# A change to a kernel

A Trainium2 kernel in raw Bass. Each change is traced through the code before it is run; then its result is given, and at the end why.

## The inputs

From the reference program:

~~~python
kernel_name = 'mk_seq_postln_d2_jaxref_r8_070d94'
~~~

The reference program's inputs, by name, type and shape:

~~~text
L0_attn_x: float32 [1, 2048, 128]
L0_attn_Wq: float32 [128, 1024]
L0_attn_Wk: float32 [128, 1024]
L0_attn_Wv: float32 [128, 1024]
L0_attn_Wo: float32 [1024, 128]
L0_attn_bo: float32 [128]
L0_ffn_W1: float32 [512, 128]
L0_ffn_b1: float32 [512]
L0_ffn_W2: float32 [128, 512]
L0_ffn_b2: float32 [128]
L1_attn_qkv_w: float32 [192, 128]
L1_attn_qkv_alpha: float32 [192, 1]
L1_attn_bias_q: float32 [1, 16, 1, 1]
L1_attn_bias_k: float32 [1, 16, 1, 1]
L1_attn_q_alpha: float32 [1, 16, 1, 1]
L1_attn_q_zp: float32 [1, 16, 1, 1]
L1_attn_k_alpha: float32 [1, 16, 1, 1]
L1_attn_k_zp: float32 [1, 16, 1, 1]
L1_attn_v_alpha: float32 [1, 16, 1, 1]
L1_attn_v_zp: float32 [1, 16, 1, 1]
L1_attn_attn_alpha: float32 [1, 16, 1, 1]
L1_attn_attn_zp: float32 [1, 16, 1, 1]
L1_attn_proj_w: float32 [128, 64]
L1_attn_proj_b: float32 [128]
L1_attn_proj_alpha: float32 [128, 1]
L1_ffn_Wg: float32 [128, 16]
L1_ffn_bg: float32 [16]
L1_ffn_W1: float32 [16, 128, 512]
L1_ffn_b1: float32 [16, 512]
L1_ffn_W2: float32 [16, 512, 128]
L1_ffn_b2: float32 [16, 128]
~~~

## The kernel

This version passes the check below. Parts that the changes do not touch are left out, as marked.

~~~python
from contextlib import ExitStack
import numpy as np
import concourse.bass as bass
from concourse import mybir
F32 = mybir.dt.float32
F16 = mybir.dt.float16
BF16 = mybir.dt.bfloat16
I32 = mybir.dt.int32
U32 = mybir.dt.uint32
ALU = mybir.AluOpType
ACT = mybir.ActivationFunctionType
AX = mybir.AxisListType.X
P = 128
S = 2048
D = 128
TILES = S // P
HEADS = 16
HD = 64
PAIRS = HEADS // 2
GROUPS = TILES // 4
RAW_MASK = -8e9
# ... lines 22 to 111 stand in the diff
            return kept.enter_context(nc.sbuf_tensor(name, shape, dt))
        def sb(name, shape, dt=F32):
            return ctx.enter_context(nc.sbuf_tensor(name, shape, dt))
        self.psum = kept.enter_context(nc.psum_tensor("psum", [P, 8, 512], F32))
        self.x = keep("x", [P, TILES, D])
        self.heads_out = keep("heads_out", [P, TILES, HEADS * HD])
        self.ident = keep("ident", [P, P])
        self.ident16 = keep("ident16", [P, P], F16)
        self.wo = keep("wo", [P, PAIRS, D])
        self.ffn_w1 = keep("ffn_w1", [P, 4, D])
        self.ffn_w2 = keep("ffn_w2", [P, 4 * D])
# ... lines 123 to 153 stand in the diff
    x_loaded = sem("x_loaded")
    cast, moved = sem("cast"), sem("moved")
    with nc.Block() as block:
        @block.sync
        def _(sp):
            sp.dma_start(m.x[:], ins["L0_attn_x"].rearrange("a (t p) d -> p (a t) d", p=P)).then_inc(x_loaded, 16)
            for t, n in enumerate(("L0_attn_Wk", "L0_attn_Wq", "L0_attn_Wv")):
                sp.dma_start(wraw[t], ins[n]).then_inc(loaded, 16)
            sp.dma_start(m.wo[:], ins["L0_attn_Wo"].rearrange("(a p) n -> p a n", p=P)).then_inc(early, 16)
            sp.dma_start(m.ffn_w1[:], ins["L0_ffn_W1"].rearrange("(a p) n -> p a n", p=P)).then_inc(early, 16)
            sp.dma_start(m.ffn_w2[:], ins["L0_ffn_W2"]).then_inc(early, 16)
            with nc.allow_non_contiguous_dma("one small vector, once"):
                sp.dma_start(m.ffn_b1[:], ins["L0_ffn_b1"].rearrange("(a p) -> p a", p=P)).then_inc(early, 16)
        @block.gpsimd
        def _(pool):
            pool.memset(m.ident[:], 0.0).then_inc(consts, 1)
            pool.memset(m.mask_ik[:], 0.0).then_inc(consts, 1)
            pool.memset(m.mask_ki[:], 0.0).then_inc(consts, 1)
            pool.wait_ge(consts, 3)
            pool.affine_select(out=m.ident[:], in_=m.ident[:], compare_op=ALU.not_equal, fill=1.0,
                               base=0, pattern=[[-1, P]], channel_multiplier=1).then_inc(consts, 1)
            pool.affine_select(out=m.mask_ik[:], in_=m.mask_ik[:], compare_op=ALU.is_ge, fill=RAW_MASK,
                               base=0, pattern=[[-1, P]], channel_multiplier=1).then_inc(consts, 1)
            pool.affine_select(out=m.mask_ki[:], in_=m.mask_ki[:], compare_op=ALU.is_ge, fill=RAW_MASK,
                               base=0, pattern=[[1, P]], channel_multiplier=-1).then_inc(consts, 1)
# ... lines 179 to 188 stand in the diff
            pe.wait_ge(x_loaded, 16)
            for b in range(4):
# ... lines 191 to 491 stand in the diff
FT = FF // P
Q1 = 64
H1 = 4
SCALE1 = H1 ** -0.5
EXPERTS = 16
CAP = S // EXPERTS
ROW = D + 1
YE = 4
SLOTS = 8
G = 512
PARAMS = ["L1_attn_bias_q", "L1_attn_bias_k", "L1_attn_q_alpha", "L1_attn_k_alpha", "L1_attn_v_alpha",
          "L1_attn_q_zp", "L1_attn_k_zp", "L1_attn_v_zp", "L1_attn_attn_alpha", "L1_attn_attn_zp"]
BQ, BK, QA, KA, VA, QZ, KZ, VZ, AA, AZ = range(10)
class Chain:
    def __init__(self, engine, sem, base=0):
        self.engine, self.sem, self.base, self.count = engine, sem, base, 0
    def mark(self, instruction):
        instruction.then_inc(self.sem, 1)
        self.count += 1
    def wait(self):
        self.engine.wait_ge(self.sem, self.base + self.count)
# ... lines 513 to 515 left out
def moments(dve, c, stats, mv):
    c.mark(dve.tensor_tensor(mv[:, :, 0:2], stats[:, :, 1:3], stats[:, :, 4:6], ALU.add))
    c.step(dve.tensor_tensor(mv[:, :, 2:3], stats[:, :, 1:2], stats[:, :, 4:5], ALU.subtract))
    c.step(dve.scalar_tensor_tensor(mv[:, :, 3:4], mv[:, :, 2:3], 0.25, mv[:, :, 2:3], ALU.mult, ALU.mult))
    c.mark(dve.tensor_scalar(mv[:, :, 0:1], mv[:, :, 0:1], 0.5, None, ALU.mult))
    c.step(dve.scalar_tensor_tensor(mv[:, :, 1:2], mv[:, :, 1:2], 1.0 / D, mv[:, :, 3:4], ALU.mult, ALU.add))
class Tail:
    def __init__(self, nc, m, ctx):
        def sb(name, shape, dt=F32):
            return ctx.enter_context(nc.sbuf_tensor(name, shape, dt))
        self.nc = nc
        self.ew1 = sb("ew1", [P, SLOTS, FF])
        self.ew2 = sb("ew2", [P, SLOTS, FT, D])
        self.eb2 = sb("eb2", [P, EXPERTS, D])
        self.x2 = sb("x2", [P, TILES, D])
        self.stats = sb("e_stats", [P, TILES, 6])
        self.mv = sb("e_mv", [P, TILES, 4])
        self.var = sb("e_var", [P, TILES])
        self.dev = sb("e_dev", [P, TILES])
        self.rstd = sb("e_rstd", [P, TILES])
        self.shift = sb("e_shift", [P, TILES])
        self.wg = sb("e_wg", [P, EXPERTS])
        self.x2t = sb("x2t", [P, 2, S], F16)
        self.wkq1 = sb("wkq1", [P, 3 * Q1], F16)
        self.ext = sb("ext", [P, 2, GROUPS])
        self.ext1 = sb("ext1", [P, 2])
        self.row = sb("row", [1, 10, HEADS])
        self.aw_row = sb("aw_row", [1, 3 * Q1])
        self.bad = sb("bad", [1, 1], I32)
        self.y1 = m.x
        self.free = m.heads_out[:].rearrange("p t n -> p (t n)")
        self.x3t = self.free[:, 3 * S:4 * S]
        self.x3 = self.free[:, 5 * S:5 * S + TILES * ROW].rearrange("p (a n) -> p a n", n=ROW)
        self.ones = sb("ones", [P, P])
        self.bo_b = sb("bo_b", [P, D])
        self.b2_b = sb("b2_b", [P, D])
        self.pb_b = sb("pb_b", [P, D])
        self.bg_b = sb("bg_b", [P, EXPERTS])
        self.pw = sb("pw", [P, Q1])
        self.pa = sb("pa", [P, 1])
    def scope(self, ctx):
        self.sb = lambda name, shape, dt=F32: ctx.enter_context(self.nc.sbuf_tensor(name, shape, dt))
# ... lines 558 to 562 left out
def layer0_rest(nc, m, t, ins, early, sem):
    sb = t.sb
# ... lines 565 to 600 left out
    loaded = sem("r_loaded")
# ... lines 602 to 614 left out
    def pair(name):
# ... lines 616 to 630 left out
    with nc.Block() as block:
        @block.sync
        def _(sp):
# ... lines 634 to 653 left out
        def _(pe):
            def turn_o(g, j):
                b = (g * 8 + j) % 3
                for a in range(4):
                    col = ((j % 2) * 4 + a) * P
# ... lines 659 to 661 left out
            def project(g, j):
# ... lines 663 to 671 left out
                hi, lo = ot_hi[(n - 1) % 3], ot_lo[(n - 1) % 3]
# ... lines 673 to 692 left out
            def range_product(g):
# ... lines 694 to 696 left out
                tok = slice(g * G, (g + 1) * G)
# ... lines 698 to 735 left out
            def step(g):
                ffn, norm, projection = g >= 0, g + 1 < GROUPS, g + 2 < GROUPS
                def half(j):
# ... lines 739 to 776 left out
        def _(act):
# ... lines 778 to 791 left out
            def place_x(g, n):
                dst = x1t[g % 2][:] if n == 0 else t.x2t[:, :, g * G:(g + 1) * G]
# ... lines 794 to 805 left out
            def step(g):
                ffn, norm, projection = g >= 0, g + 1 < GROUPS, g + 2 < GROUPS
                def half(j):
# ... lines 809 to 842 left out
        def _(dve):
# ... lines 844 to 920 left out
        def _(pool):
            pool.sem_inc(y_read, 1)
            pool.wait_ge(scale_made, 1)
            count = 0
# ... lines 925 to 939 left out
            def step_of(g):
                ffn, projection = g >= 0, g + 2 < GROUPS
                def half(j):
# ... lines 943 to 959 left out
class Front:
    def __init__(self, m, t, sem, name):
        self.m, self.t = m, t
        self.asked, self.dev_done = sem(f"{name}_asked"), sem(f"{name}_dev_done")
        self.scale_ready = sem(f"{name}_scale_ready")
        self.x3_ready = sem(f"{name}_x3_ready")
        self.x3_turned, self.x3_placed = sem(f"{name}_x3_turned"), sem(f"{name}_x3_placed")
# ... lines 967 to 970 left out
    def scale(self, dve, c):
# ... lines 972 to 1003 left out
def attention1_check(nc, m, t, sem):
    front = Front(m, t, sem, "c_front")
    sb = t.sb
# ... lines 1007 to 1012 left out
    t.rows_in = nc.dram_tensor("expert_rows", (S, ROW), F32, kind="Internal").ap()
    t.rows_out = nc.dram_tensor("expert_out", (S, D), F32, kind="Internal").ap()
    full, chain, asked, expd = (sem("c_full"), sem("c_chain"), sem("c_asked"), sem("c_exp"))
    with nc.Block() as block:
        @block.tensor
        def _(pe):
# ... lines 1019 to 1023 left out
        def _(dve):
# ... lines 1025 to 1062 left out
        def _(pool):
# ... lines 1064 to 1069 left out
        def _(sp):
# ... lines 1071 to 1075 left out
        def _(act):
# ... lines 1077 to 1079 left out
def attention1_general(nc, m, t, sem):
    sb = t.sb
    qt = t.free[0:Q1, 0:3 * S].rearrange("p (a n) -> p a n", n=S)
    vn = sb("g_vn", [P, TILES, Q1])
    rows = sb("g_rows", [1, 15, Q1])
# ... lines 1085 to 1095 left out
    at = t.free[:, 4 * S:5 * S]
# ... lines 1097 to 1108 left out
    with nc.Block() as block:
        @block.gpsimd
        def _(pool):
# ... lines 1112 to 1121 left out
        def _(pe):
            taken = pe.value_load(t.bad[0:1, 0:1], min_val=0, max_val=1)
            with pe.If(taken):
# ... lines 1125 to 1130 left out
                for k in range(3):
                    if k:
                        pe.wait_ge(dve_done, 12 + 6 * k)
                    for c in range(4):
                        o = m.psum[0:Q1, c, :]
                        w = t.wkq1[:, k * Q1:(k + 1) * Q1]
                        tok = slice(c * G, (c + 1) * G)
# ... lines 1138 to 1173 left out
        def _(act):
# ... lines 1175 to 1182 left out
        def _(dve):
            taken = dve.value_load(t.bad[0:1, 0:1], min_val=0, max_val=1)
            with dve.If(taken):
                c = Chain(dve, dve_done)
                def spread(x):
                    return x.unsqueeze(3).broadcast_to([1, x.shape[1], HEADS, H1])
# ... lines 1189 to 1204 left out
                for k in range(3):
                    assert c.count == 12 + 6 * k
                    x = qt[:, k, :]
                    col = lambda n: cols[:, n + k:n + k + 1]
# ... lines 1209 to 1266 left out
def experts(nc, m, t, ins, out, sem):
    sb = t.sb
    r = sb("e_r", [P, TILES, D])
    x3, stats, mv, var, dev, rstd, shift = t.x3, t.stats, t.mv, t.var, t.dev, t.rstd, t.shift
# ... lines 1271 to 1273 left out
    top = sb("e_top", [P, TILES, 8])
# ... lines 1275 to 1284 left out
    slot = sb("e_slot", [P, TILES])
# ... lines 1286 to 1292 left out
    back = t.free[:, S:2 * S].rearrange("p (a n) -> p a n", n=D)
# ... lines 1294 to 1297 left out
    loaded = sem("e_loaded")
    consts = sem("e_consts")
    chain = sem("e_chain")
    last_scale = sem("e_last_scale")
    lm_ready, exp_done = sem("e_lm_ready"), sem("e_exp_done")
# ... lines 1303 to 1500 left out
def build(nc, ins, out):
    with ExitStack() as kept:
        def sem(name):
            return kept.enter_context(nc.semaphore(name))
        with ExitStack() as ctx:
            m = Memory(nc, kept, ctx)
            early = sem("early")
# ... lines 1508 to 1529 left out
~~~

## The check

Each version is built for the chip and then run in the instruction-level simulator with its race detector on. The run must end, and the outputs must be finite and agree with the reference within bounds. A version can fail by a data race, a semaphore race, a deadlock, NaN or inf, wrong values, a read of memory that it has not written, or a refusal by the build. The simulator fills memory that was never written with NaN and refuses most reads of bytes that still belong to an earlier tile. The race detector takes semaphore waits and drains, with what follows from them, as order. Queue order serves between TensorE's matmuls and transposes, except in the row-tile case below; on another engine it does not order a compute instruction's write after an earlier compute instruction's read, whatever the distance. It also counts as data races, when nothing orders them, two engines on one PSUM bank and 32-partition quadrant, reads included; two matmuls from different row tiles of one tiling mode into one bank and quadrant; and two Pool instructions in which different Q7 cores both read or both write the same 16 partitions, the cores being counted from each operand's start partition. A wait on an engine's compute instruction covers its earlier compute instructions. Most reads of SBUF or PSUM bytes last written under another tensor's name are refused, padding included.

## Change 1, to the kernel above

~~~diff
--- before.py
+++ after.py
@@ -22,90 +22,80 @@
 EXP_SCALE = 1.0 / 8.0
 VW = 2 * HD + 1
 VSTRIDE = VW + 1
-ACC = 256
-RING = 4
-LEAD = 2
+ACC = HD + 2
+BUFS = 3
+HI_RING = 4
+LOW_RING = 3
+PROB_RING = 3
+LEAD = 34
+KQ_DMAS = 6
 class Unit:
-    def __init__(self, group, pair):
-        self.group = group
-        first = 2 * pair
-        self.first = pair == 0
-        self.last = pair == 2 * group + 1
-        r = [max(0, j - 4 * group) for j in (first, first + 1)]
+    def __init__(self, index):
+        self.index = index
+        self.head, within = divmod(index, UNITS_OF_HEAD)
+        self.pair, self.side = divmod(self.head, 2)
+        self.slot = self.head % 3
+        self.group, key_pair = SHAPES[within]
+        self.first = key_pair == 0
+        self.last = key_pair == 2 * self.group + 1
+        self.turn = self.head * GROUPS + self.group
+        first = 2 * key_pair
+        r = [max(0, j - 4 * self.group) for j in (first, first + 1)]
         second = 512 if r[0] == 0 else (4 - r[0]) * P
         self.keys = [(first, r[0], 0), (first + 1, r[1], second)]
         self.width = second + (4 - r[1]) * P
-UNITS = [Unit(g, p) for g in range(GROUPS) for p in range(2 * g + 2)]
+SHAPES = [(g, k) for g in range(GROUPS) for k in range(2 * g + 2)]
+UNITS_OF_HEAD = len(SHAPES)
+UNITS = [Unit(i) for i in range(HEADS * UNITS_OF_HEAD)]
 NU = len(UNITS)
-BODY = 2 * NU
-def max_jobs(group):
-    return [("max", group, r, c) for c in range(group + 1) for r in range(4)]
+PAIR_UNITS = 2 * UNITS_OF_HEAD
+class Job:
+    def __init__(self, kind, pair, group=0, blocks=()):
+        self.kind, self.pair, self.group, self.blocks = kind, pair, group, blocks
+        self.first = self.last = False
+def max_jobs(pair, g):
+    jobs = [Job("max", pair, g, [(r, c, 0, 512)]) for c in range(g) for r in range(4)]
+    jobs.append(Job("max", pair, g, [(3, g, 0, 4 * P)]))
+    jobs.append(Job("max", pair, g, [(0, g, 0, P), (2, g, P, 3 * P)]))
+    jobs.append(Job("max", pair, g, [(1, g, 0, 2 * P)]))
+    jobs[0].first = jobs[-1].last = True
+    return jobs
+def pair_jobs(pair):
+    kq = [Job("kq", pair, c) for c in range(4)]
+    v = [Job("v", pair, c) for c in range(2)]
+    shift = [Job("shift", pair, g) for g in range(GROUPS)]
+    top = [max_jobs(pair, g) for g in range(GROUPS)]
+    if pair == 0:
+        return [kq[0:2] + top[0] + kq[2:3] + shift[0:1] + top[1] + kq[3:4] + shift[1:2] + v[0:1],
+                top[2] + v[1:2] + shift[2:3], top[3] + shift[3:4]]
+    return (kq[0:1] + top[0] + kq[1:2] + shift[0:1] + top[1] + kq[2:3] + shift[1:2] + top[2] + kq[3:4]
+            + shift[2:3] + v + top[3] + shift[3:4])
 def job_plan():
-    plan = [[] for _ in range(NU)]
-    def put(step, ahead, jobs):
-        plan[step] += [(ahead, j) for j in jobs]
-    m0, m1, m2, m3 = max_jobs(0), max_jobs(1), max_jobs(2), max_jobs(3)
-    put(0, 1, [("kq", 0)])
-    put(0, 0, m3[0:1])
-    put(1, 0, m3[1:3] + [("shift", 2)])
-    put(2, 1, [("kq", 1)])
-    put(2, 0, m3[3:5])
-    put(3, 0, m3[5:7])
-    put(4, 1, [("kq", 2)])
-    put(4, 0, m3[7:9])
-    put(5, 0, m3[9:11])
-    put(6, 1, [("kq", 3)])
-    put(6, 0, m3[11:13])
-    put(7, 0, m3[13:16])
-    put(9, 0, [("shift", 3)])
-    put(9, 1, [("v", 0)])
-    put(10, 1, [("v", 1)] + m0[0:2])
-    put(11, 1, m0[2:4] + m1[0:1])
-    put(12, 1, m1[1:4])
-    put(13, 1, [("shift", 0)] + m1[4:6])
-    put(14, 1, m1[6:8] + m2[0:1])
-    put(15, 1, m2[1:3])
-    put(16, 1, [("shift", 1)] + m2[3:5])
-    put(17, 1, m2[5:7])
-    put(18, 1, m2[7:10])
-    put(19, 1, m2[10:12])
+    plan = {i: [] for i in range(-1, NU)}
+    plan[-1], early, late = pair_jobs(0)
+    for jobs, begin, steps in ((early, 0, 4), (late, 4, 6)):
+        for k, job in enumerate(jobs):
+            plan[begin + k * steps // len(jobs)].append(job)
+    for pair in range(1, PAIRS):
+        jobs = pair_jobs(pair)
+        begin = pair * PAIR_UNITS - LEAD
+        for k, job in enumerate(jobs):
+            plan[begin + k * PAIR_UNITS // len(jobs)].append(job)
     return plan
 PLAN = job_plan()
-LAST_KQ = [(1, ("kq", 3)) in step for step in PLAN].index(True)
-FIRST_JOBS = [what for step in PLAN for ahead, what in step if ahead]
-JOBS_PER_TRIP = 2 * sum(len(p) for p in PLAN)
-assert JOBS_PER_TRIP % 2 == 0
-class Job:
-    def __init__(self, index, trip, head, what):
-        self.bank = index % 2
-        self.before = index // 2 + (0 if trip is None else trip * (JOBS_PER_TRIP // 2))
-        self.head = head
-        self.side = head % 2
-        self.kind = what[0]
-        self.what = what
-        self.trip = trip
-    def heads_done(self):
-        return self.head if self.trip is None else self.trip * 2 + self.head
-    def shifts_done(self, group):
-        return self.heads_done() * GROUPS + group
-def jobs_of(trip, step):
-    if step is None:
-        return [Job(i, None, 0, w) for i, w in enumerate(FIRST_JOBS)]
-    at = len(FIRST_JOBS)
-    for s in range(step):
-        at += len(PLAN[s % NU])
-    return [Job(at + i, trip, step // NU + ahead, w) for i, (ahead, w) in enumerate(PLAN[step % NU])]
-def shift_job(trip, head, group):
-    if trip is None:
-        return [j for j in jobs_of(None, None) if j.what == ("shift", group)][0], 0
-    if group < 2 and head == 0:
-        steps, head, back = range(NU, BODY), 2, JOBS_PER_TRIP // 2
-    else:
-        steps, back = range(BODY), 0
-    for s in steps:
-        for j in jobs_of(trip, s):
-            if j.what == ("shift", group) and j.head == head:
-                return j, back
+def place_all():
+    order = list(PLAN[-1]) + UNITS[0:2]
+    for i in range(NU):
+        order += PLAN[i]
+        if i + 2 < NU:
+            order.append(UNITS[i + 2])
+    for n, what in enumerate(order):
+        what.buf, what.turns = n % BUFS, n // BUFS
+    halved = [what for what in order if isinstance(what, Job) and what.kind in ("kq", "v")]
+    for n, job in enumerate(halved):
+        job.place = n
+    return {(job.pair, job.group): job for job in halved if job.kind == "kq"}
+KQ = place_all()
 class Memory:
     def __init__(self, nc, kept, ctx):
         def keep(name, shape, dt=F32):
@@ -123,31 +113,27 @@
         self.ffn_b1 = keep("ffn_b1", [P, 4])
         self.xt_hi = sb("xt_hi", [P, S], F16)
         self.xt_lo = sb("xt_lo", [P, S], F16)
-        self.wkq_hi = sb("wkq_hi", [P, HEADS + 1, 2 * HD], F16)
-        self.wkq_lo = sb("wkq_lo", [P, HEADS + 1, 2 * HD], F16)
-        self.wv_hi = sb("wv_hi", [P, (HEADS + 1) * HD], F16)
-        self.wv_lo = sb("wv_lo", [P, (HEADS + 1) * HD], F16)
+        self.w_hi = sb("w_hi", [P, 3, HEADS * HD], F16)
+        self.w_lo = sb("w_lo", [P, 3, HEADS * HD], F16)
         self.identb = sb("identb", [P, P], BF16)
         self.mask_ik = sb("mask_ik", [P, P], BF16)
         self.mask_ki = sb("mask_ki", [P, P], BF16)
-        self.kq_hi = sb("kq_hi", [P, S], F16)
-        self.kq_lo = sb("kq_lo", [P, S], F16)
-        self.k_hh = [sb(f"k_hh{i}", [P, S], F16) for i in range(2)]
-        self.q_hl = [sb(f"q_hl{i}", [P, S], F16) for i in range(2)]
-        self.k_l1 = [sb(f"k_l1{i}", [HD + 1, S], F16) for i in range(2)]
-        self.q_hm = [sb(f"q_hm{i}", [HD + 1, S], F16) for i in range(2)]
-        self.v = [sb(f"v{i}", [P, TILES, VSTRIDE], F16) for i in range(2)]
-        self.part_max = sb("part_max", [P, 2, 4, 4])
-        self.neg_max = sb("neg_max", [P, 2, 4], F16)
-        self.prob = [sb(f"prob{i}", [P, 1024]) for i in range(RING)]
-        self.prob_hi = [sb(f"prob_hi{i}", [P, 1024], F16) for i in range(RING)]
-        self.prob_lo = [sb(f"prob_lo{i}", [P, 1024], F16) for i in range(RING)]
-        self.acc_copy = sb("acc_copy", [P, 2, 4, VW])
-        self.acc_sum = sb("acc_sum", [P, 2, 4, HD])
-        self.inv_sum = sb("inv_sum", [P, 2, 4, 1])
-        self.scores = [self.psum[:, 2 * b:2 * b + 2, :].rearrange("p b n -> p (b n)") for b in range(2)]
-        self.bank = [self.psum[:, 4 + b, :] for b in range(2)]
-        self.acc = [self.psum[:, 6 + b, :] for b in range(2)]
+        self.kq_hi = sb("kq_hi", [P, 2, S], F16)
+        self.kq_lo = sb("kq_lo", [P, 2, S], F16)
+        self.k_hh = [sb(f"k_hh{i}", [P, S], F16) for i in range(3)]
+        self.q_hl = [sb(f"q_hl{i}", [P, S], F16) for i in range(3)]
+        self.k_l1 = [sb(f"k_l1{i}", [HD + 1, S], F16) for i in range(3)]
+        self.q_hm = [sb(f"q_hm{i}", [HD + 1, S], F16) for i in range(3)]
+        self.v = [sb(f"v{i}", [P, TILES, VSTRIDE], F16) for i in range(3)]
+        self.part_max = sb("part_max", [P, 2, 2, 4, 4])
+        self.neg_max = sb("neg_max", [P, 2, 2, 4], F16)
+        self.shift = sb("shift", [8, GROUPS, P], F16)
+        self.prob = [sb(f"prob{i}", [P, 1024]) for i in range(PROB_RING)]
+        self.prob_hi = [sb(f"prob_hi{i}", [P, 1024], F16) for i in range(HI_RING)]
+        self.prob_lo = [sb(f"prob_lo{i}", [P, 1024], F16) for i in range(LOW_RING)]
+        self.inv_sum = sb("inv_sum", [P, 2, 4])
+        self.buf = [self.psum[:, 2 * b:2 * b + 2, :].rearrange("p b n -> p (b n)") for b in range(BUFS)]
+        self.acc = [self.psum[:, 6 + b, 0:4 * ACC].rearrange("p (t n) -> p t n", n=ACC) for b in range(2)]
 def setup(nc, m, ins, early, sem):
     wraw = [m.heads_out[:, t, :] for t in range(3)]
     loaded, consts, turned, ready = sem("loaded"), sem("consts"), sem("turned"), sem("ready")
@@ -179,10 +165,8 @@
             pool.wait_ge(consts, 4)
             pool.tensor_scalar(m.ident16[:], m.ident[:], 1.0, None, ALU.mult).then_inc(consts, 1)
             pool.tensor_scalar(m.identb[:], m.ident[:], 1.0, None, ALU.mult).then_inc(consts, 1)
-            for side in range(2):
-                pool.memset(m.v[side][:, :, 2 * HD:VW], 1.0).then_inc(consts, 1)
-            for w in (m.wkq_hi[:, HEADS, :], m.wkq_lo[:, HEADS, :], m.wv_hi[:, HEADS * HD:], m.wv_lo[:, HEADS * HD:]):
-                pool.memset(w, 0.0).then_inc(consts, 1)
+            for v in m.v:
+                pool.memset(v[:, :, 2 * HD:VW], 1.0).then_inc(consts, 1)
         @block.tensor
         def _(pe):
             pe.wait_ge(consts, 4)
@@ -191,301 +175,304 @@
                 for t in range(4):
                     last = pe.transpose(m.psum[:, b, t * P:(t + 1) * P], m.x[:, 4 * b + t, :], m.ident[:])
                 last.then_inc(turned, 1)
-        def heads_of(w):
-            return w.rearrange("p (h d) -> p h d", d=HD)
         @block.scalar
         def _(act):
             for b in range(4):
                 act.wait_ge(turned, b + 1)
                 act.activation(m.xt_hi[:, b * 512:(b + 1) * 512], m.psum[:, b, :], ACT.Copy).then_inc(cast, 1)
             act.wait_ge(loaded, 48)
-            act.activation(m.wkq_hi[:, 0:HEADS, 0:HD], heads_of(wraw[0]), ACT.Copy).then_inc(cast, 1)
-            act.activation(m.wkq_hi[:, 0:HEADS, HD:2 * HD], heads_of(wraw[1]), ACT.Copy).then_inc(cast, 1)
-            act.activation(m.wv_hi[:, 0:HEADS * HD], wraw[2], ACT.Copy).then_inc(cast, 1)
+            for t in range(3):
+                act.activation(m.w_hi[:, t, :], wraw[t], ACT.Copy).then_inc(cast, 1)
         @block.vector
         def _(dve):
-            for side in range(2):
-                dve.memset(m.k_l1[side][HD:HD + 1, :], 1.0).then_inc(moved, 1)
+            for k in m.k_l1:
+                dve.memset(k[HD:HD + 1, :], 1.0).then_inc(moved, 1)
             for b in range(4):
                 dve.wait_ge(cast, b + 1)
                 c = slice(b * 512, (b + 1) * 512)
                 dve.tensor_tensor(m.xt_lo[:, c], m.psum[:, b, :], m.xt_hi[:, c], ALU.subtract).then_inc(ready, 1)
-            dve.wait_ge(loaded, 48)
-            for t in range(2):
+            for t in range(3):
                 dve.wait_ge(cast, 5 + t)
-                c = slice(t * HD, (t + 1) * HD)
-                dve.tensor_tensor(m.wkq_lo[:, 0:HEADS, c], heads_of(wraw[t]), m.wkq_hi[:, 0:HEADS, c],
-                                  ALU.subtract).then_inc(ready, 1)
-            dve.wait_ge(cast, 7)
-            dve.tensor_tensor(m.wv_lo[:, 0:HEADS * HD], wraw[2], m.wv_hi[:, 0:HEADS * HD],
-                              ALU.subtract).then_inc(ready, 1)
+                dve.tensor_tensor(m.w_lo[:, t, :], wraw[t], m.w_hi[:, t, :], ALU.subtract).then_inc(ready, 1)
 def attention(nc, m, sem):
-    bank_full = [sem("bank_full0"), sem("bank_full1")]
-    bank_free = [sem("bank_free0"), sem("bank_free1")]
+    full = [sem(f"buf_full{b}") for b in range(BUFS)]
+    free = [sem(f"buf_free{b}") for b in range(BUFS)]
     high_done = sem("high_done")
-    low_done = sem("low_done")
-    kq_spread = sem("kq_spread")
+    spread = [[sem(f"spread{i}{c}") for c in range(4)] for i in range(3)]
     neg_max_ready = sem("neg_max_ready")
-    scores_full = sem("scores_full")
-    exp_done = sem("exp_done")
-    low_dve = sem("low_dve")
-    low_pool = sem("low_pool")
-    prob_free = sem("prob_free")
+    low_dve, low_pool = sem("low_dve"), sem("low_pool")
+    weighed = sem("weighed")
     acc_free = sem("acc_free")
     inv_ready = sem("inv_ready")
-    sum_ready = sem("sum_ready")
-    norm_done = sem("norm_done")
+    CHUNK = 16 * (KQ_DMAS + 1)
     def share(u):
-        return u.width * 9 // 640 * 32
-    def load_wait(engine, count):
-        engine.wait_ge(kq_spread, 96 * count)
+        return u.width // 64 * (32 if u.index >= NU - LEAD else 18)
+    def spread_count(head):
+        return (head // 3 + 1) * CHUNK
     with nc.Block() as block:
         @block.tensor
         def _(pe):
+            def take(what):
+                if what.turns > 0:
+                    pe.wait_ge(free[what.buf], what.turns)
+                return m.buf[what.buf]
+            def kq(job):
+                out = take(job)
+                c = slice(job.group * 512, (job.group + 1) * 512)
+                w = slice(job.pair * P, (job.pair + 1) * P)
+                for k in range(2):
+                    o = out[:, k * 512:(k + 1) * 512]
+                    pe.matmul(o, m.w_hi[:, k, w], m.xt_hi[:, c], start=True, stop=False)
+                    pe.matmul(o, m.w_hi[:, k, w], m.xt_lo[:, c], start=False, stop=False)
+                    last = pe.matmul(o, m.w_lo[:, k, w], m.xt_hi[:, c], start=False, stop=True)
+                last.then_inc(full[job.buf], 1)
+            def values(job):
+                out = take(job)
+                w = slice(job.pair * P, (job.pair + 1) * P)
+                for t in range(8):
+                    tok = slice((8 * job.group + t) * P, (8 * job.group + t + 1) * P)
+                    o = out[:, t * P:(t + 1) * P]
+                    pe.matmul(o, m.xt_hi[:, tok], m.w_hi[:, 2, w], start=True, stop=False)
+                    pe.matmul(o, m.xt_hi[:, tok], m.w_lo[:, 2, w], start=False, stop=False)
+                    last = pe.matmul(o, m.xt_lo[:, tok], m.w_hi[:, 2, w], start=False, stop=True)
+                last.then_inc(full[job.buf], 1)
+            def maxima(job):
+                out = take(job)
+                g = job.group
+                if job.first:
+                    pe.wait_ge(high_done, KQ[job.pair, g].place + 1)
+                for n, (r, c, col, width) in enumerate(job.blocks):
+                    q = slice((4 * g + r) * P, (4 * g + r + 1) * P)
+                    k = slice(c * 512, c * 512 + width)
+                    for side in range(2):
+                        rows = slice(side * HD, (side + 1) * HD)
+                        o = out[:, side * 512 + col:side * 512 + col + width]
+                        last = pe.matmul(o, m.kq_hi[rows, 1, q], m.kq_hi[rows, 0, k], start=(n == 0), stop=(c < g),
+                                         skip_group_check=True)
+                    if c == g:
+                        for side in range(2):
+                            end = side * 512 + col + width
+                            last = pe.matmul(out[:, end - P:end], m.identb[:], m.mask_ik[:], start=False, stop=True,
+                                             skip_group_check=True)
+                last.then_inc(full[job.buf], 1)
+            def turn_shift(job):
+                out = take(job)
+                pe.wait_ge(neg_max_ready, 4 * job.pair + job.group + 1)
+                pe.matmul(out[0:8, 0:P], m.neg_max[:, job.group % 2, :, :].rearrange("p a r -> p (a r)"), m.ident16[:],
+                          start=True, stop=True).then_inc(full[job.buf], 1)
             def run(job):
-                full, free = bank_full[job.bank], bank_free[job.bank]
-                out = m.bank[job.bank]
-                if job.trip is not None or job.before > 0:
-                    pe.wait_ge(free, job.before)
                 if job.kind == "kq":
-                    c = slice(job.what[1] * 512, (job.what[1] + 1) * 512)
-                    h = job.heads_done()
-                    hi = m.wkq_hi[:, bass.ds(h, 1), :].rearrange("p a n -> p (a n)")
-                    lo = m.wkq_lo[:, bass.ds(h, 1), :].rearrange("p a n -> p (a n)")
-                    pe.matmul(out, hi, m.xt_hi[:, c], start=True, stop=False)
-                    pe.matmul(out, hi, m.xt_lo[:, c], start=False, stop=False)
-                    pe.matmul(out, lo, m.xt_hi[:, c], start=False, stop=True).then_inc(full, 1)
+                    kq(job)
                 elif job.kind == "v":
-                    h = job.heads_done()
-                    hi = m.wv_hi[:, bass.ds(h * HD, HD)]
-                    lo = m.wv_lo[:, bass.ds(h * HD, HD)]
-                    for t in range(8):
-                        tok = slice((8 * job.what[1] + t) * P, (8 * job.what[1] + t + 1) * P)
-                        o = out[:, t * HD:(t + 1) * HD]
-                        pe.matmul(o, m.xt_hi[:, tok], hi, start=True, stop=False)
-                        pe.matmul(o, m.xt_hi[:, tok], lo, start=False, stop=False)
-                        last = pe.matmul(o, m.xt_lo[:, tok], hi, start=False, stop=True)
-                    last.then_inc(full, 1)
+                    values(job)
                 elif job.kind == "max":
-                    _, g, r, c = job.what
-                    if (g, r, c) == (0, 0, 0):
-                        load_wait(pe, job.heads_done() + 1)
-                    tile = 4 * g + r
-                    q = m.q_hl[job.side][0:HD, tile * P:(tile + 1) * P]
-                    width = 512 if c < g else (r + 1) * P
-                    k = m.k_hh[job.side][0:HD, c * 512:c * 512 + width]
-                    last = pe.matmul(out[:, 0:width], q, k, start=True, stop=(c < g))
-                    if c == g:
-                        last = pe.matmul(out[:, width - P:width], m.identb[:], m.mask_ik[:],
-                                         start=False, stop=True)
-                    last.then_inc(full, 1)
+                    maxima(job)
                 else:
-                    g = job.what[1]
-                    pe.wait_ge(neg_max_ready, job.shifts_done(g) + 1)
-                    for r in range(4):
-                        last = pe.matmul(out[0:1, r * P:(r + 1) * P], m.neg_max[:, g % 2, r:r + 1],
-                                         m.ident16[:], start=True, stop=True)
-                    last.then_inc(full, 1)
-            def scores(trip, s):
-                u, head = UNITS[s % NU], s // NU
-                out = m.scores[s % 2]
-                units = s if trip is None else trip * BODY + s
-                if trip is not None or s >= 2:
-                    pe.wait_ge(exp_done, units - 1)
+                    turn_shift(job)
+            def scores(u):
+                out = take(u)
                 if u.first:
-                    job, back = shift_job(trip, head, u.group)
-                    pe.wait_ge(bank_free[job.bank], job.before - back + 1)
-                side = head % 2
+                    pe.wait_ge(spread[u.slot][u.group], spread_count(u.head))
+                k_hh, q_hl, k_l1, q_hm = m.k_hh[u.slot], m.q_hl[u.slot], m.k_l1[u.slot], m.q_hm[u.slot]
                 for j, r, col in u.keys:
                     n = (4 - r) * P
                     o = out[:, col:col + n]
                     keys = slice(j * P, (j + 1) * P)
                     queries = slice((4 * u.group + r) * P, (4 * u.group + 4) * P)
-                    pe.matmul(o, m.k_hh[side][:, keys], m.q_hl[side][:, queries], start=True, stop=False)
+                    pe.matmul(o, k_hh[:, keys], q_hl[:, queries], start=True, stop=False)
                     if j >= 4 * u.group:
                         pe.matmul(o[:, 0:P], m.identb[:], m.mask_ki[:], start=False, stop=False)
-                    last = pe.matmul(o, m.k_l1[side][:, keys], m.q_hm[side][:, queries], start=False, stop=True)
-                last.then_inc(scores_full, 1)
-            def weigh(trip, s):
-                u, side = UNITS[s % NU], s // NU
-                pe.wait_ge(low_dve, trip * BODY + s + 1)
-                pe.wait_ge(low_pool, trip * BODY + s + 1)
-                if u.first:
-                    pe.wait_ge(acc_free, trip * 2 * GROUPS + side * GROUPS + u.group + 1)
+                    last = pe.matmul(o, k_l1[:, keys], q_hm[:, queries], start=False, stop=True)
+                last.then_inc(full[u.buf], 1)
+            def weigh(u):
+                pe.wait_ge(low_dve, u.index + 1)
+                pe.wait_ge(low_pool, u.index + 1)
+                if u.first and u.turn > 1:
+                    pe.wait_ge(acc_free, u.turn - 1)
+                hi, lo = m.prob_hi[u.index % HI_RING], m.prob_lo[u.index % LOW_RING]
+                acc, v = m.acc[u.turn % 2], m.v[u.slot]
                 for j, first, col in u.keys:
                     for r in range(first, 4):
                         c = slice(col + (r - first) * P, col + (r - first + 1) * P)
-                        a = (r % 2) * ACC
-                        o = m.acc[r // 2][:, a:a + VW]
-                        pe.matmul(o, m.prob_hi[s % RING][:, c], m.v[side][:, j, 0:VW],
-                                  start=(j == 0 and r % 2 == 0), stop=False, skip_group_check=True)
-                        last = pe.matmul(o[:, HD:VW], m.prob_lo[s % RING][:, c], m.v[side][:, j, HD:VW],
-                                         start=False, stop=(j == 4 * u.group + r), skip_group_check=True)
-                last.then_inc(prob_free, 1)
-            for job in jobs_of(None, None):
+                        end = j == 4 * u.group + r
+                        pe.matmul(acc[:, r, 0:HD + 1], hi[:, c], v[:, j, HD:VW], start=(j == 0 and r == 0), stop=False,
+                                  skip_group_check=True)
+                        pe.matmul(acc[:, r, 0:HD], hi[:, c], v[:, j, 0:HD], start=False, stop=False,
+                                  skip_group_check=True)
+                        last = pe.matmul(acc[:, r, 0:HD + 1], lo[:, c], v[:, j, HD:VW], start=False, stop=end,
+                                         skip_group_check=True)
+                last.then_inc(weighed, 1)
+            for job in PLAN[-1]:
                 run(job)
-            for s in range(LEAD):
-                scores(None, s)
-            with pe.Fori(0, PAIRS) as trip:
-                for s in range(BODY):
-                    jobs = jobs_of(trip, s)
-                    half = (len(jobs) + 1) // 2
-                    for job in jobs[:half]:
-                        run(job)
-                    scores(trip, s + LEAD)
-                    for job in jobs[half:]:
-                        run(job)
-                    weigh(trip, s)
+            scores(UNITS[0])
+            scores(UNITS[1])
+            for i in range(NU):
+                for job in PLAN[i]:
+                    run(job)
+                if i + 2 < NU:
+                    scores(UNITS[i + 2])
+                if i > 0:
+                    weigh(UNITS[i - 1])
+            weigh(UNITS[NU - 1])
         @block.scalar
         def _(act):
-            def run(job):
-                full, free = bank_full[job.bank], bank_free[job.bank]
-                src = m.bank[job.bank]
-                if job.kind == "max":
-                    return
-                act.wait_ge(full, job.before + 1)
-                if job.kind == "kq":
-                    c = slice(job.what[1] * 512, (job.what[1] + 1) * 512)
-                    if job.what[1] == 0 and not (job.trip is None):
-                        load_wait(act, job.heads_done())
-                    act.activation(m.kq_hi[:, c], src, ACT.Copy).then_inc(high_done, 1)
-                elif job.kind == "v":
-                    v = m.v[job.side][:, 8 * job.what[1]:8 * job.what[1] + 8, HD:2 * HD]
-                    act.activation(v, src.rearrange("p (t d) -> p t d", d=HD), ACT.Copy).then_inc(high_done, 1)
-                else:
-                    g = job.what[1]
-                    act.activation(m.q_hm[job.side][HD:HD + 1, g * 512:(g + 1) * 512], src[0:1, :],
-                                   ACT.Copy).then_inc(free, 1)
-            def exp_high(trip, s):
-                u = UNITS[s % NU]
-                n = s if trip is None else trip * BODY + s
-                act.wait_ge(scores_full, n + 1)
-                act.wait_ge(prob_free, n + 1)
-                act.activation(m.prob_hi[s % RING][:, 0:u.width], m.scores[s % 2][:, 0:u.width], ACT.Exp,
-                               scale=EXP_SCALE)
-            def exp_full(s):
-                u = UNITS[s % NU]
-                act.activation(m.prob[s % RING][:, 0:u.width], m.scores[s % 2][:, 0:u.width], ACT.Exp,
-                               scale=EXP_SCALE).then_inc(exp_done, 1)
-            def copy_acc(trip, s):
-                g = UNITS[s % NU].group
-                n = trip * 2 * GROUPS + (s // NU) * GROUPS + g
-                act.wait_ge(prob_free, trip * BODY + s + 1 + RING)
-                act.wait_ge(norm_done, n + 1)
-                for b in range(2):
-                    src = m.acc[b].rearrange("p (t n) -> p t n", n=ACC)[:, :, 0:VW]
-                    last = act.activation(m.acc_copy[:, g % 2, 2 * b:2 * b + 2, :], src, ACT.Copy)
-                last.then_inc(acc_free, 1)
-            for job in jobs_of(None, None):
-                run(job)
-            for s in range(LEAD - 1):
-                exp_high(None, s)
-                exp_full(s)
-            with act.Fori(0, PAIRS) as trip:
-                for s in range(BODY):
-                    exp_high(trip, s + LEAD - 1)
-                    if s > 0 and UNITS[(s - 1) % NU].last:
-                        copy_acc(trip, s - 1)
-                    for job in jobs_of(trip, s):
-                        run(job)
-                    exp_full(s + LEAD - 1)
-                copy_acc(trip, BODY - 1)
+            def kq_high(job):
+                c = slice(job.group * 512, (job.group + 1) * 512)
+                if job.pair > 0:
+                    for head in (2 * job.pair - 2, 2 * job.pair - 1):
+                        act.wait_ge(spread[head % 3][job.group], spread_count(head))
+                act.wait_ge(full[job.buf], job.turns + 1)
+                act.activation(m.kq_hi[:, :, c], m.buf[job.buf].rearrange("p (b n) -> p b n", b=2), ACT.Copy)\
+                    .then_inc(high_done, 1)
+            def v_high(job):
+                src = m.buf[job.buf].rearrange("p (t d) -> p t d", d=P)
+                tiles = slice(8 * job.group, 8 * job.group + 8)
+                act.wait_ge(full[job.buf], job.turns + 1)
+                for side in range(2):
+                    head = 2 * job.pair + side
+                    if head > 2:
+                        act.wait_ge(weighed, (head - 2) * UNITS_OF_HEAD)
+                    last = act.activation(m.v[head % 3][:, tiles, HD:2 * HD], src[:, :, side * HD:(side + 1) * HD], ACT.Copy)
+                last.then_inc(high_done, 1)
+            def high(jobs):
+                for job in jobs:
+                    if job.kind == "kq":
+                        kq_high(job)
+                    elif job.kind == "v":
+                        v_high(job)
+            def exponents(u):
+                i = u.index
+                src = m.buf[u.buf][:, 0:u.width]
+                act.wait_ge(full[u.buf], u.turns + 1)
+                if i >= HI_RING:
+                    act.wait_ge(weighed, i - HI_RING + 1)
+                act.activation(m.prob_hi[i % HI_RING][:, 0:u.width], src, ACT.Exp, scale=EXP_SCALE)
+                if i >= PROB_RING:
+                    act.wait_ge(low_dve, i - PROB_RING + 1)
+                    act.wait_ge(low_pool, i - PROB_RING + 1)
+                act.activation(m.prob[i % PROB_RING][:, 0:u.width], src, ACT.Exp, scale=EXP_SCALE)\
+                    .then_inc(free[u.buf], 1)
+            high(PLAN[-1])
+            for i in range(NU):
+                exponents(UNITS[i])
+                if i > 0:
+                    high(PLAN[i - 1])
         @block.vector
         def _(dve):
-            def run(job):
-                full, free = bank_full[job.bank], bank_free[job.bank]
-                src = m.bank[job.bank]
-                if job.kind == "shift":
-                    return
-                if job.kind == "max":
-                    _, g, r, c = job.what
-                    dve.wait_ge(full, job.before + 1)
-                    width = 512 if c < g else (r + 1) * P
-                    dve.tensor_reduce(m.part_max[:, g % 2, r, c:c + 1], src[:, 0:width], AX, ALU.max).then_inc(free, 1)
-                    if (r, c) == (3, g):
-                        dve.wait_ge(free, job.before + 1)
-                        dve.wait_ge(bank_free[1 - job.bank], job.before + job.bank)
-                        dve.tensor_reduce(m.neg_max[:, g % 2, :], m.part_max[:, g % 2, :, 0:g + 1], AX, ALU.max,
-                                          negate=True).then_inc(neg_max_ready, 1)
-                    return
-                k = job.what[1] + (4 if job.kind == "v" else 0)
-                dve.wait_ge(high_done, job.heads_done() * 6 + k + 1)
-                if job.kind == "kq":
-                    c = slice(job.what[1] * 512, (job.what[1] + 1) * 512)
-                    dve.tensor_tensor(m.kq_lo[:, c], src, m.kq_hi[:, c], ALU.subtract).then_inc(free, 1)
-                else:
-                    t = slice(8 * job.what[1], 8 * job.what[1] + 8)
-                    dve.tensor_tensor(m.v[job.side][:, t, 0:HD], src.rearrange("p (t d) -> p t d", d=HD),
-                                      m.v[job.side][:, t, HD:2 * HD], ALU.subtract).then_inc(free, 1)
-            def low(trip, s):
-                u = UNITS[s % NU]
-                dve.wait_ge(exp_done, trip * BODY + s + 1)
+            def kq_low(job):
+                c = slice(job.group * 512, (job.group + 1) * 512)
+                dve.wait_ge(high_done, job.place + 1)
+                dve.tensor_tensor(m.kq_lo[:, :, c], m.buf[job.buf].rearrange("p (b n) -> p b n", b=2), m.kq_hi[:, :, c],
+                                  ALU.subtract).then_inc(free[job.buf], 1)
+            def v_low(job):
+                src = m.buf[job.buf].rearrange("p (t d) -> p t d", d=P)
+                tiles = slice(8 * job.group, 8 * job.group + 8)
+                dve.wait_ge(high_done, job.place + 1)
+                for side in range(2):
+                    v = m.v[(2 * job.pair + side) % 3]
+                    last = dve.tensor_tensor(v[:, tiles, 0:HD], src[:, :, side * HD:(side + 1) * HD], v[:, tiles, HD:2 * HD],
+                                             ALU.subtract)
+                last.then_inc(free[job.buf], 1)
+            def maxima(job):
+                g = job.group
+                src = m.buf[job.buf].rearrange("p (b n) -> p b n", b=2)
+                dve.wait_ge(full[job.buf], job.turns + 1)
+                for r, c, col, width in job.blocks:
+                    last = dve.tensor_reduce(m.part_max[:, g % 2, :, r, c:c + 1], src[:, :, col:col + width], AX, ALU.max)
+                last.then_inc(free[job.buf], 1)
+                if job.last:
+                    dve.wait_ge(free[job.buf], job.turns + 1)
+                    dve.tensor_reduce(m.neg_max[:, g % 2, :, :], m.part_max[:, g % 2, :, :, 0:g + 1], AX, ALU.max,
+                                      negate=True).then_inc(neg_max_ready, 1)
+            def place_shift(job):
+                if job.pair > 0:
+                    for head in (2 * job.pair - 2, 2 * job.pair - 1):
+                        dve.wait_ge(spread[head % 3][job.group], spread_count(head))
+                dve.wait_ge(full[job.buf], job.turns + 1)
+                dve.tensor_copy(m.shift[:, job.group, :], m.buf[job.buf][0:8, 0:P]).then_inc(free[job.buf], 1)
+            def run(jobs, kinds):
+                for job in jobs:
+                    if job.kind not in kinds:
+                        continue
+                    if job.kind == "kq":
+                        kq_low(job)
+                    elif job.kind == "v":
+                        v_low(job)
+                    elif job.kind == "max":
+                        maxima(job)
+                    else:
+                        place_shift(job)
+            def low(u):
+                i = u.index
+                dve.wait_ge(free[u.buf], u.turns + 1)
+                if i >= LOW_RING:
+                    dve.wait_ge(weighed, i - LOW_RING + 1)
                 c = slice(0, share(u))
-                b = s % RING
-                dve.tensor_tensor(m.prob_lo[b][:, c], m.prob[b][:, c], m.prob_hi[b][:, c],
+                dve.tensor_tensor(m.prob_lo[i % LOW_RING][:, c], m.prob[i % PROB_RING][:, c], m.prob_hi[i % HI_RING][:, c],
                                   ALU.subtract).then_inc(low_dve, 1)
-            def invert(trip, s):
-                g = UNITS[s % NU].group
-                n = trip * 2 * GROUPS + (s // NU) * GROUPS + g
-                dve.wait_ge(acc_free, n + 2)
-                dve.reciprocal(m.inv_sum[:, g % 2, :, :], m.acc_copy[:, g % 2, :, 2 * HD:VW]).then_inc(inv_ready, 1)
-            for job in jobs_of(None, None):
-                run(job)
-            with dve.Fori(0, PAIRS) as trip:
-                for s in range(BODY):
-                    low(trip, s)
-                    for job in jobs_of(trip, s):
-                        run(job)
-                    if s > 0 and UNITS[(s - 1) % NU].last:
-                        invert(trip, s - 1)
-                invert(trip, BODY - 1)
+            def invert(u):
+                dve.wait_ge(weighed, u.index + 1)
+                dve.reciprocal(m.inv_sum[:, u.turn % 2, :], m.acc[u.turn % 2][:, :, HD]).then_inc(inv_ready, 1)
+            def normalise(u):
+                out = m.heads_out[:, 4 * u.group:4 * u.group + 4, u.head * HD:(u.head + 1) * HD]
+                dve.wait_ge(inv_ready, u.turn + 1)
+                dve.tensor_tensor(out, m.acc[u.turn % 2][:, :, 0:HD],
+                                  m.inv_sum[:, u.turn % 2, :].unsqueeze(2).broadcast_to([P, 4, HD]), ALU.mult)\
+                    .then_inc(acc_free, 1)
+            run(PLAN[-1], ("kq", "v", "max", "shift"))
+            for i in range(NU):
+                low(UNITS[i])
+                if i > 1 and UNITS[i - 2].last:
+                    invert(UNITS[i - 2])
+                if i > 0:
+                    run(PLAN[i - 1], ("kq", "v"))
+                run(PLAN[i], ("max", "shift"))
+                if i > 1 and UNITS[i - 2].last:
+                    normalise(UNITS[i - 2])
+            invert(UNITS[NU - 1])
+            normalise(UNITS[NU - 1])
         @block.gpsimd
         def _(pool):
-            def low(trip, s):
-                u = UNITS[s % NU]
-                pool.wait_ge(exp_done, trip * BODY + s + 1)
+            for u in UNITS:
+                i = u.index
+                pool.wait_ge(free[u.buf], u.turns + 1)
+                if i >= LOW_RING:
+                    pool.wait_ge(weighed, i - LOW_RING + 1)
                 c = slice(share(u), u.width)
-                b = s % RING
-                pool.tensor_tensor(m.prob_lo[b][:, c], m.prob[b][:, c], m.prob_hi[b][:, c],
+                pool.tensor_tensor(m.prob_lo[i % LOW_RING][:, c], m.prob[i % PROB_RING][:, c], m.prob_hi[i % HI_RING][:, c],
                                    ALU.subtract).then_inc(low_pool, 1)
-            def normalise(trip, s):
-                u, side = UNITS[s % NU], s // NU
-                g = u.group
-                n = trip * 2 * GROUPS + side * GROUPS + g
-                pool.wait_ge(inv_ready, n + 1)
-                a = m.acc_copy[:, g % 2, :, :]
-                pool.tensor_tensor(m.acc_sum[:, g % 2, :, :], a[:, :, 0:HD], a[:, :, HD:2 * HD],
-                                   ALU.add).then_inc(sum_ready, 1)
-                pool.wait_ge(sum_ready, n + 1)
-                out = m.heads_out[:, 4 * g:4 * g + 4, bass.ds(trip * 2 * HD + side * HD, HD)]
-                pool.tensor_tensor(out, m.acc_sum[:, g % 2, :, :],
-                                   m.inv_sum[:, g % 2, :, :].broadcast_to([P, 4, HD]), ALU.mult).then_inc(norm_done, 1)
-            pool.sem_inc(prob_free, RING)
-            pool.sem_inc(acc_free, 1)
-            pool.sem_inc(norm_done, 2)
-            with pool.Fori(0, PAIRS) as trip:
-                for s in range(BODY):
-                    low(trip, s)
-                    if s > 1 and UNITS[(s - 2) % NU].last:
-                        normalise(trip, s - 2)
-                normalise(trip, BODY - 1)
         @block.sync
         def _(sp):
-            def spread(heads, side):
-                hi, lo = m.kq_hi, m.kq_lo
-                for dst, src in ((m.k_hh[side][0:HD, :], hi[0:HD, :]), (m.q_hl[side][0:HD, :], hi[HD:P, :]),
-                                 (m.k_hh[side][HD:P, :], hi[0:HD, :]), (m.q_hl[side][HD:P, :], lo[HD:P, :]),
-                                 (m.k_l1[side][0:HD, :], lo[0:HD, :]), (m.q_hm[side][0:HD, :], hi[HD:P, :])):
-                    sp.dma_start(dst, src).then_inc(kq_spread, 16)
-            last = [j for j in jobs_of(None, None) if j.kind == "kq"][-2:]
-            for j in last:
-                sp.wait_ge(bank_free[j.bank], j.before + 1)
-            spread(0, 0)
-            with sp.Fori(0, PAIRS) as trip:
-                for head in range(2):
-                    for j in [j for j in jobs_of(trip, head * NU + LAST_KQ) if j.kind == "kq"]:
-                        sp.wait_ge(bank_free[j.bank], j.before + 1)
-                    spread(None, (head + 1) % 2)
+            def send_kq(head, c):
+                i, side = head % 3, head % 2
+                at, rows, done = slice(c * 512, (c + 1) * 512), slice(side * HD, (side + 1) * HD), spread[head % 3][c]
+                sp.dma_start(m.k_hh[i][0:HD, at], m.kq_hi[rows, 0, at]).then_inc(done, 16)
+                sp.dma_start(m.q_hl[i][0:HD, at], m.kq_hi[rows, 1, at]).then_inc(done, 16)
+                sp.dma_start(m.k_hh[i][HD:P, at], m.kq_hi[rows, 0, at]).then_inc(done, 16)
+                sp.dma_start(m.q_hl[i][HD:P, at], m.kq_lo[rows, 1, at]).then_inc(done, 16)
+                sp.dma_start(m.k_l1[i][0:HD, at], m.kq_lo[rows, 0, at]).then_inc(done, 16)
+                sp.dma_start(m.q_hm[i][0:HD, at], m.kq_hi[rows, 1, at]).then_inc(done, 16)
+            def send_shift(head, g):
+                i, side = head % 3, head % 2
+                sp.dma_start(m.q_hm[i][HD:HD + 1, g * 512:(g + 1) * 512].rearrange("a (r n) -> a r n", n=P),
+                             m.shift[4 * side:4 * side + 4, g, :]).then_inc(spread[i][g], 16)
+            def scored(head):
+                u = UNITS[(head + 1) * UNITS_OF_HEAD - 1]
+                sp.wait_ge(full[u.buf], u.turns + 1)
+            kept = []
+            for i in range(-1, NU):
+                for job in PLAN[i]:
+                    if job.kind in ("kq", "shift"):
+                        kept += [(2 * job.pair, job), (2 * job.pair + 1, job)]
+                while kept and (kept[0][0] < 3 or i >= (kept[0][0] - 2) * UNITS_OF_HEAD - 2):
+                    head, job = kept.pop(0)
+                    sp.wait_ge(free[job.buf], job.turns + 1)
+                    if head > 2:
+                        scored(head - 3)
+                    if job.kind == "kq":
+                        send_kq(head, job.group)
+                    else:
+                        send_shift(head, job.group)
 ROUND = 12582912.0
 EPS = 1e-5
 FF = 512
~~~

### Trace

1. The diff, in order.
   - Constants, `Unit`, `Job`, `job_plan`, `place_all`: the trip loop is unrolled to 320 units (20 per head). Three two-bank PSUM buffers are shared by scores and jobs, and the jobs of pairs 1 to 7 start 34 units early.
   - `Memory`: three slots for `k_hh`, `q_hl`, `k_l1`, `q_hm`, `v`; pair-wide `kq_hi`/`kq_lo`; new `shift`; `part_max`/`neg_max` indexed by `g % 2`; acc in banks 6 and 7.
   - `setup`: weights as `w_hi`/`w_lo [P,3,1024]`, with memsets for three slots.
   - `attention`: semaphores `full[b]`, `free[b]`, `spread[i][c]`, `neg_max_ready`, `weighed`. PE, ACT, DVE, Pool and SP streams are rewritten.

2. Space, in bytes per partition.
   - heads_out 65,536 and x 8,192 make 73,728.
   - ident and ident16 add 768; wo and ffn add 8,208: 82,704.
   - xt adds 8,192, w adds 12,288, identb and masks add 768: 103,952.
   - kq adds 16,384 and the twelve slot tensors add 49,152: 169,488.
   - v adds 12,480: 181,968. part_max 256, neg_max 32, shift 1,024 and inv_sum 32 bring 183,312.
   - prob 12,288, hi 8,192 and lo 6,144 bring 209,936.
   The Trainium skill's SBUF page gives about 208 KiB usable, which is 212,992. The tensors fit with roughly 3 KB over.

3. Do PE and `place_all` agree on buffers? Order is PLAN[-1], s0, s1, PLAN[0], s2, PLAN[1], s3; PE issues exactly that. `take` waits `free[buf] >= turns`, so a buffer's turns are strictly successive, and increments from ACT and DVE on one semaphore cannot overtake each other. ACT does exp(i+1) and then high(PLAN[i]), the same order.

4. Does DVE deadlock by handling kq/v of PLAN[i] one iteration later than max/shift? Take PLAN[3] of pair 0 = max, v1, shift2. The buffer of shift2 is that of s4, freed by exp4, which needs `weighed >= 1` and `low_dve >= 2`; both are earlier. v1 is freed at DVE iteration 4 after low(4), which needs exp4 and `weighed >= 2`, that is weigh(1), issued at PE iteration 2. No cycle there.

5. Accumulators. `start=(j == 0 and r == 0)` clears the bank's bits, and the three later column groups overwrite on their first write. This is the one-`first_mm`-per-bank idiom that the Trainium skill's PSUM page describes, with disjoint columns. Column 64 holds the ones sum. `acc_free >= turn - 1` orders the reuse after normalise of turn-2.

6. Rings and v. prob_hi waits `weighed >= i-3`, prob waits both low counters, prob_lo waits `weighed >= i-2`. For v, head 3 into slot 0 waits `weighed >= 20`, all of head 0. Head 0's v1 (step 3) is written by DVE before low(5), and weigh(10), the first reader of tile 8, waits `low_dve >= 11`.

7. Spread. Each chunk gets six kq DMAs and one shift DMA, 7 × 16 = 112 = CHUNK. Reuse by head+3 follows `scored(head)`, after PE has waited the full 112. A partial count cannot satisfy it.

8. Now the job schedule, since two pairs might overlap. Pair 0's late part is `top[3] + shift[3]`, 12 + 3 + 1 = 16 jobs, at step 4 + k*6//16:
   - k=0..2 at 4; 3..5 at 5; 6, 7 at 6; 8..10 at 7; 11..13 at 8; 14, 15 at 9.
   Pair 1 begins at 40 - 34 = 6, at step 6 + k*40//46:
   - k=0 (kq0) and k=1 at 6; k=2 at 7; k=3 at 8; k=4 (kq1) at 9; k=5 (shift0) at 10.
   So pair 1 overlaps pair 0 at steps 6 to 9.

9. Does kq0 of pair 1 destroy `kq_hi` chunk 0 under pair 0's maxima? The c=0 maxima are k=0..3, steps 4 and 5. ACT waits `full` of the later kq0, and the TensorE page says matmuls complete in program order. At step 9, kq1 comes behind all maxima of pair 0. This use is ordered.

10. Does `neg_max_ready` keep its numbering under the overlap? The reader is `pe.wait_ge(neg_max_ready, 4 * job.pair + job.group + 1)`, which presumes increments in the order (pair, group). Increments occur at jobs with `last`:
   - pair 0 g0, g1 in PLAN[-1]: values 1, 2.
   - pair 0 g2, job k=10 of the early list: 10*4//13 = 3, step 3: value 3.
   - pair 1 g0, last job k=3, step 8: value 4.
   - pair 0 g3, last job k=14, step 9: value 5.
   DVE's `run(PLAN[i], ("max", "shift"))` goes step by step, so pair 1 g0 really increments before pair 0 g3.

11. Consequence: PE's shift of pair 0 g3 (k=15, step 9) waits for 0 + 3 + 1 = 4, already met by pair 1 g0. It then reads `m.neg_max[:, 1, :, :]`, which DVE writes only in the step-9 reduce. Could `take` still order it? PE order near there is: pair 1 k=3, s10, max k=14, shift3. Three places back is pair 1 k=3, so `free` covers DVE only to that reduce, which precedes the pair 0 g3 neg_max. Buffer availability does not close it. max k=14 is only filled just before, and DVE must wait for it, reduce it, wait on `free`, and reduce again; nothing holds PE for that.

12. Is the harm visible as values? Stale g1 maxima would sit in the shift row. As the shift is common to a query's keys, softmax may tolerate it, so value failure is uncertain. The unordered write and read of the same SBUF bytes are certain. All the `neg_max_ready` increments come from DVE in its own order, so it is less naturally a semaphore race.

13. Elsewhere: pair 1 shift0 waits 5, which pair 0 g3 supplies. From pair 2 on, begin 40p-34 follows the previous pair's last step 40p-35, so no overlap recurs. The fault is confined to the pair 0/1 seam.

14. Weighing: space, buffers, rings and accumulators hold in the printed lines. The count at the seam between pairs 0 and 1 is off by one event on every schedule, leaving PE's read of `neg_max[:, 1]` unordered against DVE's write. The forecast is a data race in the attention block, near unit 9.

Verdict before the run: it fails with a data race (chance of passing: 5 in 100).

### Result

The version failed with a data race.

~~~text
RaceCondition: Single-core race (core 0)
WRITE(neg_max) without proper synchronization with prior op READ(neg_max) which is PE instruction #436, but this WRITE is only synchronized with PE instructions through #435.
Prior Instruction I-659 :  PE Matmult wait:S[neg_max_ready]>=4 out=[dt.float32@psum_set:[[4096, 8], [1, 128]]] in=[dt.float16@ident16_set:[[128, 128], [1, 128]], dt.float16@neg_max_set+8:[[16, 128], [1, 8]]] start_tensor_calc=True stop_tensor_calc=True tile_size=(128, 32) tile_position=(0, 0)  update:S[buf_full0]++1
Current Instruction I-13493 : DVE TensorReduce wait:S[buf_free2]>=20 out=[dt.float16@neg_max_set+8:[[16, 128], [1, 8]]] in=[dt.float32@part_max_set+32:[[64, 128], [4, 8], [1, 4]]] op=AluOpType.max axis=AxisListType.X negate=True  update:S[neg_max_ready]++1
~~~

## Trying a fix

Steps 10 and 11. PE #436 is pair 0's last shift: buffer 0, wait 4, slot 1 (`neg_max_set+8`). The DVE write is max k=14: place 59 gives buffer 2, turns 19, hence `buf_free2` >= 20. Ending pair 0's jobs before step 6 restores the numbering and keeps `LEAD`.

~~~diff
--- before.py
+++ after.py
@@ -74,5 +74,5 @@
     plan = {i: [] for i in range(-1, NU)}
     plan[-1], early, late = pair_jobs(0)
-    for jobs, begin, steps in ((early, 0, 4), (late, 4, 6)):
+    for jobs, begin, steps in ((early, 0, 4), (late, 4, 2)):
         for k, job in enumerate(jobs):
             plan[begin + k * steps // len(jobs)].append(job)
~~~

The 16 late jobs fall eight each in steps 4 and 5, before pair 1 begins at 6, so event 4 becomes pair 0 group 3's and pair 1 group 0's becomes 5. The denser steps could deadlock over buffers, but exp5 and exp6 need only weigh(1), weigh(2) and earlier low parts, issued beforehand. `place_all` renumbers every stream alike and no space is added. A fault elsewhere that this race hid is the main remaining risk. Chance of passing: 85 in 100.

The patched version passed the check.

The pass confirms that ending pair 0's jobs at step 5 removes the race; the patched version was not run on a chip. It cures the fault and gives up only the spreading of those jobs over steps 6 to 9, beside pair 1's. `begin` could be mended instead, so that pair 1 starts at 10 and every later pair four units later too, since pair 1 alone moved would overlap pair 2 at 46; that was not run. The forecast's "need only" is loose: both units also wait for `full[u.buf]`. No deadlock appeared.

## Why change 1 failed

The deciding rule is in the code: `pe.wait_ge(neg_max_ready, 4 * job.pair + job.group + 1)` counts reduces in pair-and-group order, so the closing reduces of the groups must be issued in that order. Here pair 1 group 0's reduce came before pair 0 group 3's and met the wait for 4.

The original kernel had a like count, but m3 ended at step 7 and the next head's m0 began at 10.

On a chip the harm is real: engines synchronize only through semaphores, per the Trainium skill's architecture page, so PE can take pair 0's g1 maxima.

The trace in hindsight. Steps 10 and 11 decided it, and they hold. Recounting step 8 gives the same steps (46 jobs for pair 1). Step 12's doubt about values was not tested: the check stopped at the race. Step 13's claim that later pairs do not overlap agrees with the patched version, which shortens pair 0's late part only; pair 1 still begins at 6 and pair 2 at 46.

To carry over. When producers of successive work items are scheduled ahead, list the increments of each shared counting semaphore in issue order at every seam between items, and check that each wait's number belongs to the producer it means.
